# A change to a kernel

A Trainium2 kernel in raw Bass. Each change is traced through the code before it is run; then its result is given, and at the end why.

## The inputs

The reference program's inputs, by name, type and shape:

~~~text
L0_attn_x: float32 [2, 2048, 256]
L0_attn_means: float32 [8, 256]
L0_attn_prompt_weight: float32 [16, 256]
L0_attn_x_proj_weight: float32 [64, 256]
L0_attn_dt_projs_weight: float32 [256, 32]
L0_attn_dt_projs_bias: float32 [256]
L0_attn_A_logs: float32 [256, 16]
L0_attn_Ds: float32 [256]
L0_ffn_w_gate: float32 [256, 8]
L0_ffn_w1: float32 [8, 256, 512]
L0_ffn_w3: float32 [8, 256, 512]
L0_ffn_w2: float32 [8, 512, 256]
~~~

## The kernel

This version passes the check below. Parts that the changes do not touch are left out, as marked.

~~~python
from contextlib import ExitStack
import concourse.bass as bass
from concourse import mybir
F32 = mybir.dt.float32
U32 = mybir.dt.uint32
I32 = mybir.dt.int32
ALU = mybir.AluOpType
ACT = mybir.ActivationFunctionType
AX = mybir.AxisListType.X
P = 128
BATCH, LEN, D = 2, 2048, 256
TOK = BATCH * LEN
NT = TOK // P
KC = D // P
NB = 8
NS, DTR = 16, 32
NX = DTR + 2 * NS
E, H = 8, 512
HC = H // P
ROWW = D + 2
FT = (2 * TOK) // P + E - 1
FTP = FT + 1
CH = 512
NCH = TOK // CH
CPB = LEN // CH
TPC = CH // P
DG = 32
G = D // DG
NH = 4
RING = 4
SPI = G
REST = range(SPI * NCH + 1, FT)
CONST_LOADS = 12
EPS_LN, EPS_NORM = 1e-5, 1e-12
BIG = 3.0e38
def program(nc, x_in, means_in, prompt_in, xproj_in, dtw_in, dtb_in, alog_in, ds_in, gate_in, w1_in, w3_in, w2_in, out):
    with ExitStack() as ctx:
        def sb(name, shape, dt=F32):
            return ctx.enter_context(nc.sbuf_tensor(name, shape, dt))
        def sem(name):
            return ctx.enter_context(nc.semaphore(name))
        def dram(name, shape):
            return nc.dram_tensor(name, shape, F32, kind="Internal").ap()
        xs_d = dram("xs_d", [TOK, ROWW])
        xe_d = dram("xe_d", [FTP * P, ROWW])
        bc_d = dram("bc_d", [NCH, 2 * NS, CH])
        dd_d = dram("dd_d", [NCH * D, 2 * CH])
# ... lines 48 to 57 left out
        row = w2x[:, :].rearrange("p (t c) -> p t c", c=ROWW)
# ... lines 59 to 69 left out
        meta = sb("meta", [P, SPI, 2])
        etab = sb("etab", [1, FTP], I32)
        pool = sb("pool", [P, 5128])
        xr = pool[:, 0:512].rearrange("p (s c) -> p s c", s=2)
# ... lines 74 to 76 left out
        ye = pool[:, 2560:3072].rearrange("p (s c) -> p s c", s=2)
        flat = ring[:, :, :, :].rearrange("p a b c -> p (a b c)")
        def prep_buffers(v, el1, osort):
            return dict(xsr=v[:, 0:TPC * ROWW].rearrange("p (t c) -> p t c", c=ROWW),
                        xd=v[:, 2056:2568], el=[v[:, 2568:3080], el1],
                        dd=[v[:, 3080 + 1024 * h:4104 + 1024 * h].rearrange("p (k c) -> p k c", k=2) for h in range(KC)],
                        osort=osort)
# ... lines 84 to 96 left out
        pos_a = sb("pos_a", [P, NT], U32)
# ... lines 98 to 102 left out
        def cut(n, parts=P):
            r = room[0] if room[0][1] + n <= room[0][2] else room[1]
            a = r[1]
            r[1] += n
            assert r[1] <= r[2]
            return r[0][0:parts, a:a + n]
        xnT = cut(2 * KC * CH).rearrange("p (s k c) -> p s k c", s=2, k=KC)
        lg = cut(NT * 16).rearrange("p (t c) -> p t c", c=16)
        pad = cut(2 * ROWW).rearrange("p (s c) -> p s c", s=2)
        dsb = cut(D)
        ones = cut(2 * NB * NT)
        tri = cut(P)
# ... lines 115 to 125 left out
        mk = cut(2 * NT * NB).rearrange("p (a t k) -> p a t k", a=2, k=NB)
        o1 = cut(NT * NB).rearrange("p (t k) -> p t k", k=NB)
        o2 = cut(NT * NB).rearrange("p (t k) -> p t k", k=NB)
        sc = cut(NT * NB).rearrange("p (t k) -> p t k", k=NB)
        l2 = cut(NT * NB).rearrange("p (t k) -> p t k", k=NB)
        eq = cut(NT * NB).rearrange("p (t k) -> p t k", k=NB)
        mx = cut(NT)
        m1 = cut(NT)
        m2 = cut(NT)
        mn8 = cut(NT)
        pr = cut(NT)
        cn = cut(2 * NT * NB)
        cs = cut(2 * NT * NB)
        ex = cut(2 * NT * NB)
        adr = cut(2 * NT * NB).rearrange("p (a t k) -> p a t k", a=2, k=NB)
# ... lines 141 to 144 left out
        posf = cut(NT)
# ... lines 146 to 163 left out
        def ps(name, cols):
            return ctx.enter_context(nc.psum_tensor(name, [P, cols], F32))
        pb = ps("pb", 1024)
# ... lines 167 to 170 left out
        py = ps("py", 512)
# ... lines 172 to 184 left out
        S = {n: sem(n) for n in names}
        x_sem = [S["x_in0"], S["x_in1"]]
        dd_in = [S["dd_in0"], S["dd_in1"]]
        xr_in = [S["xr_in0"], S["xr_in1"]]
        block = ctx.enter_context(nc.Block())
        def apart(eng):
            eng.sem_inc(S["passed"], 1)
        def unit_index(chunk, g):
            return chunk * G + g
        @block.sync
        def _(sp):
# ... lines 196 to 213 left out
            def load_sorted(c):
                sp.wait_ge(S[f"xs_put{c // CPB}"], 16 * NT // BATCH)
                if c >= 2:
                    sp.wait_ge(S["pr_tr"], c - 1)
                    sp.wait_ge(S["pr_ids"], c - 1)
                sp.dma_start(prep[c % 2]["xsr"], xs_v[c]).then_inc(S[f"xs_in{c % 2}"], 16)
            load_sorted(0)
            acc_v = acc_d.rearrange("(q j p) d -> q p j d", p=P, j=TPC)
# ... lines 222 to 224 left out
            def store_dd(c):
                for h in range(KC):
                    sp.wait_ge(S["pr_du"], KC * c + h + 1)
                    sp.dma_start(dd_d[D * c + P * h:D * c + P * h + P, :],
                                 prep[c % 2]["dd"][h].rearrange("p k c -> p (k c)")).then_inc(S[f"dd_put{c % 2}{h}"], 16)
            def load_dd(c, g):
                if not (isinstance(c, int) and c == 0 and g < 2):
                    sp.wait_ge(S["exp_done"], unit_index(c, g) - 1)
                    apart(sp)
                    sp.wait_ge(S["dbu_done"], 2 * (unit_index(c, g) - 1))
                apart(sp)
                for q in range(P // DG):
                    sp.dma_start(dd[DG * q:DG * q + DG, g % 2, :, :].rearrange("p k c -> p (k c)"),
                                 dd_d[bass.ds(unit_index(c, g) * DG, DG), :]).then_inc(dd_in[g % 2], 16)
            def load_bc(c, parity):
                for q in range(P // DG):
                    for r in range(2):
                        n = r * NS + NH * q
                        src = bc_d[bass.ds(c, 1), n:n + NH, :].rearrange("o n c -> o (n c)").to_broadcast([DG, NH * CH])
                        sp.dma_start(bc[DG * q:DG * q + DG, parity, r, :, :] if isinstance(parity, int) else
                                     bc[DG * q:DG * q + DG, bass.ds(parity, 1), r, :, :], src).then_inc(S["bc_in"], 16)
            def load_w2():
                sp.wait_ge(S["xe_put1"], 16 * NT)
                sp.wait_ge(S["xe_put2"], 16 * NT)
                for e in range(E):
                    sp.dma_start(w2[:, e * HC * D:(e + 1) * HC * D].rearrange("p (k d) -> p k d", k=HC),
                                 w2_in[e].rearrange("(k p) d -> p k d", p=P)).then_inc(S["w2_in"], 16)
            sp.wait_ge(S["acc_put"], 16 * NCH)
            load_sorted(1)
            load_sorted(2)
            for c in range(NCH):
                if c + 3 < NCH:
                    load_sorted(c + 3)
                store_dd(c)
                if c == NCH - 2:
                    sp.wait_ge(S["bc_put0"], 16 * NCH // 2)
                    load_bc(0, 0)
                    for h in range(KC):
                        sp.wait_ge(S[f"dd_put0{h}"], 16 * (NCH // 2 - 1))
                    load_dd(0, 0)
                    load_dd(0, 1)
            load_w2()
            for n in range(KC * 2):
                sp.wait_ge(S[f"dd_put{n // 2}{n % 2}"], 16 * NCH // 2)
            for n in range(2):
                sp.wait_ge(S[f"bc_put{n}"], 16 * NCH // 2)
            xe_v = xe_d.rearrange("(t p) c -> t p c", p=P)
            def load_tile(j, parity, slot):
                v = xe_v[bass.ds(j, 1), :, :].rearrange("o p c -> (o p) c")
                sp.dma_start(xr[:, parity, :], v[:, 0:D]).then_inc(xr_in[parity], 16)
                sp.dma_start(meta[:, slot, :], v[:, D:ROWW]).then_inc(xr_in[parity], 16)
            sp.wait_ge(S["pr_du"], KC * NCH)
            load_tile(0, 0, 0)
            load_tile(1, 1, 1)
            def turn(c):
                for s in range(SPI):
                    if not (isinstance(c, int) and s < 2):
                        load_dd(c, s)
                    if s == 3:
                        if not isinstance(c, int):
                            sp.wait_ge(S["hc_done"], G * c)
                            apart(sp)
                        sp.wait_ge(S["bc_in"], 128 * (c + 1))
                        if not isinstance(c, int):
                            apart(sp)
                        load_bc((c + 1) % NCH, (c + 1) % 2)
                    j = SPI * c + 1 + s
                    sp.wait_ge(S["xtr_done"], j)
                    if not isinstance(c, int):
                        apart(sp)
                    load_tile(j + 1, s % 2, (s + 2) % SPI)
            turn(0)
            with sp.Fori(1, NCH) as c:
                turn(c)
            for j in REST:
                if j + 1 < FT:
                    sp.wait_ge(S["xtr_done"], j)
                    load_tile(j + 1, (j + 1) % 2, (j + 1) % SPI)
            def load_part(dst, src):
                for q in range(NCH):
                    part = slice(TPC * D * q, TPC * D * q + TPC * D)
                    sp.dma_start(dst[:, part], src.rearrange("(p r) d -> p (r d)", p=P)[:, part]).then_inc(S[f"parts_in{q}"], 16)
            sp.wait_ge(S["sum_done"], G * NCH)
            sp.wait_ge(S["yb_put"], 16 * (TPC * NCH + 1))
# ... lines 309 to 312 left out
            for q in range(NCH):
                part = slice(TPC * D * q, TPC * D * q + TPC * D)
                for dst, src in ((w1, y_d[0:TOK, :]), (w3, y_d[TOK:2 * TOK, :])):
                    sp.dma_start(dst[:, part], src.rearrange("(p r) d -> p (r d)", p=P)[:, part]).then_inc(S[f"parts_in{q}"], 16)
            for q in range(NCH):
                sp.wait_ge(S["out_ready"], 2 * q + 2)
# ... lines 319 to 323 left out
        def _(po):
            po.memset(ident[:, :], 0.0).then_inc(S["pool_step"], 1)
            po.memset(fold[:, :], 0.0).then_inc(S["pool_step"], 1)
            po.memset(tri, 1.0).then_inc(S["pool_step"], 1)
            po.wait_ge(S["pool_step"], 3)
            po.affine_select(out=ident[:, :], in_=ident[:, :], compare_op=ALU.not_equal, fill=1.0, base=0,
                             pattern=[[-1, P]], channel_multiplier=1).then_inc(S["pool_const"], 1)
            for q in range(P // DG):
                po.affine_select(out=fold[:, :], in_=fold[:, :], compare_op=ALU.not_equal, fill=1.0, base=-DG * q,
                                 pattern=[[-1, DG]], channel_multiplier=1).then_inc(S["pool_step"], 1)
                po.wait_ge(S["pool_step"], 4 + q)
            po.affine_select(out=tri, in_=tri, compare_op=ALU.is_gt, fill=0.0, base=0,
                             pattern=[[1, P]], channel_multiplier=-1).then_inc(S["pool_const"], 1)
            po.iota(row_u.bitcast(I32)[:, :, D:D + 1], [[P, NT], [0, 1]], base=0, channel_multiplier=1).then_inc(S["pool_const"], 1)
            po.iota(pad.bitcast(I32)[:, :, D:D + 1], [[P, 2], [0, 1]], base=2 * TOK, channel_multiplier=1).then_inc(S["pad_ready"], 1)
            po.iota(km8, [[1, NB]], base=-NB, channel_multiplier=0, allow_small_or_imprecise_dtypes=True).then_inc(S["pool_const"], 1)
            po.iota(jt, [[1, FTP]], base=0, channel_multiplier=0, allow_small_or_imprecise_dtypes=True).then_inc(S["pool_const"], 1)
            po.iota(c512, [[CH, NCH]], base=0, channel_multiplier=0, allow_small_or_imprecise_dtypes=True).then_inc(S["pool_const"], 1)
            po.iota(iota512[:, :], [[1, CH]], base=0, channel_multiplier=0, allow_small_or_imprecise_dtypes=True).then_inc(S["pool_const"], 1)
            def scatter(dst, index, t, done):
                po.indirect_dma_start(dst[:, :], bass.IndirectOffsetOnAxis(ap=index[:, t:t + 1], axis=0),
                                      row[:, t, :], None).then_inc(done, 16)
            po.wait_ge(S["pad_ready"], 3)
            for at, end, name in ((0, 32, "yb_put"), (32, 80, "ye_put0"), (80, P, "ye_put1")):
                po.dma_start(y_d[2 * TOK + at:2 * TOK + end, :], pad[at:end, 0, 0:D]).then_inc(S[name], 16)
            po.wait_ge(S["pos_ready"], 1)
            po.wait_ge(S["probs_ready"], 1)
            po.wait_ge(S["ln_rows"], NT)
            po.wait_ge(S["pool_const"], 3)
            for t in range(NT):
                scatter(xs_d, pos_a, t, S[f"xs_put{t // (NT // BATCH)}"])
            po.wait_ge(S["ffn_pos_ready"], 1)
            po.wait_ge(S["pad_put"], 32)
            for t in range(NT):
                scatter(xe_d, pos_1, t, S["xe_put1"])
            po.wait_ge(S["xe_put1"], 16 * NT)
            po.wait_ge(S["xs_put0"], 16 * NT // BATCH)
            po.wait_ge(S["xs_put1"], 16 * NT // BATCH)
            po.tensor_copy(row[:, :, D + 1], prob2[:, :]).then_inc(S["pool_const"], 1)
            po.iota(row_u.bitcast(I32)[:, :, D:D + 1], [[P, NT], [0, 1]], base=TOK, channel_multiplier=1).then_inc(S["pool_const"], 1)
            po.wait_ge(S["pool_const"], 9)
            for t in range(NT):
                scatter(xe_d, pos_2, t, S["xe_put2"])
            def put_expert(j, slot, parity):
                po.wait_ge(S["ye_done"], j + 2)
                apart(po)
                po.indirect_dma_start(y_d[:, :], bass.IndirectOffsetOnAxis(ap=meta.bitcast(U32)[:, slot, 0:1], axis=0),
                                      ye[:, parity, :], None).then_inc(S[f"ye_put{parity}"], 16)
            def add_scan(c, n):
                po.wait_ge(S["yb_done"], c + 1)
                apart(po)
                po.indirect_dma_start(acc_d[:, :], bass.IndirectOffsetOnAxis(ap=idb[:, n:n + 1], axis=0), yb[:, n, :], None,
                                      compute_op=ALU.add).then_inc(S["yb_put"], 16)
            po.wait_ge(S["acc_put"], 16 * NCH)
            po.wait_ge(S["yb_put"], 16)
            def turn(c):
                for s in range(SPI):
                    po.wait_ge(S["h_ready"], unit_index(c, s) + 1)
                    if isinstance(c, int):
                        c_rows = bc[:, 0, 1, :, :].rearrange("p n c -> p (n c)")
                    else:
                        apart(po)
                        c_rows = bc[:, bass.ds(c % 2, 1), 1, :, :].rearrange("p o n c -> p (o n c)")
                    r = ring[:, s % RING, :, :].rearrange("p n c -> p (n c)")
                    po.tensor_tensor(r, r, c_rows, ALU.mult).then_inc(S["hc_done"], 1)
                    if s in (3, 4, 5, 6) and not isinstance(c, int):
                        add_scan(c - 1, s - 3)
                    put_expert(SPI * c + s, s, s % 2)
# ... lines 392 to 405 left out
        def _(ac):
# ... lines 407 to 445 left out
            def take_u(c):
                ac.wait_ge(S["pr_tr"], c + 1)
                if c >= 3:
                    ac.wait_ge(S["pr_x"], c - 2)
                    ac.wait_ge(S["pr_du"], KC * (c - 2))
                for k in range(KC):
                    ac.copy(ut[c % 3][:, k, :], rows_ps[c % 2][k]).then_inc(S["pr_ut"], 1)
            def take_x(c):
                xd = prep[c % 2]["xd"]
                ac.wait_ge(S["pr_x"], c + 1)
                if c >= 2:
                    ac.wait_ge(S[f"bc_put{c % 2}"], 16 * (c // 2))
                    ac.wait_ge(S["pr_dp"], KC * (c - 1))
                ac.copy(xd[0:NX, :], x_ps[c % 2][0:NX, :]).then_inc(S["pr_xd"], 1)
                ac.wait_ge(S["pr_xd"], c + 1)
                ac.dma_start(bc_d[c], xd[DTR:NX, :]).then_inc(S[f"bc_put{c % 2}"], 16)
            def softplus_abs(c):
                for h in range(KC):
                    ac.wait_ge(S["pr_dp"], KC * c + h + 1)
                    if c >= 2:
                        ac.wait_ge(S["pr_de"], KC * (c - 2) + h + 1)
                    ac.activation(prep[c % 2]["el"][h], delta_ps[h][:, :], ACT.Abs, bias=dtb[:, h:h + 1]).then_inc(S["pr_ab"], 1)
            def softplus_exp(c):
                for h in range(KC):
                    e = prep[c % 2]["el"][h]
                    ac.wait_ge(S["pr_ab"], KC * c + h + 1)
                    ac.activation(e, e, ACT.Exp, scale=-1.0).then_inc(S["pr_ex"], 1)
            def softplus_ln(c):
                for h in range(KC):
                    e = prep[c % 2]["el"][h]
                    ac.wait_ge(S["pr_ex"], KC * c + h + 1)
                    ac.activation(e, e, ACT.Ln, bias=1.0).then_inc(S["pr_ln"], 1)
            def exps(c, g):
                u = unit_index(c, g)
                ac.wait_ge(dd_in[g % 2], 64 * (c * (G // 2) + g // 2 + 1))
                if not (isinstance(c, int) and c == 0 and g < RING):
                    ac.wait_ge(S["sum_done"], u - RING + 1)
                for n in range(NH):
                    ins = ac.activation(ring[:, g % RING, n, :], dd[:, g % 2, 0, :], ACT.Exp,
                                        scale=aneg[:, NH * g + n:NH * g + n + 1])
                ins.then_inc(S["exp_done"], 1)
            def take_y(c, g, last=False):
                u = unit_index(c, g)
                ac.wait_ge(S["ytr_done"], u + 1)
                if not last:
                    ac.wait_ge(S["sum_done"], u + 2)
                if g == 0 and not (isinstance(c, int) and c == 0):
                    ac.wait_ge(S["yb_done"], c)
                ac.copy(ya[:, :, DG * g:DG * g + DG], pz[:, 384:512].rearrange("p (j d) -> p j d", j=TPC)).then_inc(S["ya_done"], 1)
            def hand_over(c):
                ac.wait_ge(S["ya_done"], G * (c + 1))
                ac.wait_ge(S["yb_put"], 64 * c + 16)
                ac.copy(idb[:, :], ids[:, c * TPC:c * TPC + TPC] if isinstance(c, int) else ids[:, bass.ds(c * TPC, TPC)]).then_inc(S["idb_done"], 1)
                ac.wait_ge(S["idb_done"], c + 1)
                ac.copy(yb[:, :, :].rearrange("p t c -> p (t c)"), ya[:, :, :].rearrange("p t c -> p (t c)")).then_inc(S["yb_done"], 1)
            def take_sum(c, g):
                u = unit_index(c, g)
                ac.wait_ge(S["sum_done"], u + 1)
                if not (isinstance(c, int) and c == 0 and g == 0):
                    ac.wait_ge(S["ytr_done"], u)
                ac.copy(y1[:, :], pz[:, 256:384]).then_inc(S["y1_done"], 1)
# ... lines 507 to 516 left out
            ac.wait_ge(S["aneg_exp"], 2)
            def evac_xt(j, parity):
                ac.wait_ge(S["xtr_done"], j + 1)
                ac.copy(xt[:, parity, :], pt[:, 0:D]).then_inc(S["xt_done"], 1)
            def tanh(j, parity):
                ac.wait_ge(S["a_done"], j + 1)
                ac.activation(sg[:, parity, :], fa[parity][:, :], ACT.Tanh, scale=0.5).then_inc(S["tanh_done"], 1)
            def evac_ht(j):
                ac.wait_ge(S["htr_done"], j + 1)
                ac.copy(ht, pt[:, :]).then_inc(S["ht_done"], 1)
            def evac_y(j, parity, slot, before):
                ac.wait_ge(S["w2_done"], j + 1)
                ac.wait_ge(S[f"ye_put{parity}"], before)
                ac.activation(ye[:, parity, :], py[:, 0:D], ACT.Copy, scale=meta[:, slot, 1:2]).then_inc(S["ye_done"], 1)
            ac.sem_inc(S["ye_done"], 1)
            evac_xt(0, 0)
            tanh(0, 0)
            evac_xt(1, 1)
            for h in range(KC):
                ac.wait_ge(S[f"dd_put1{h}"], 16 * NCH // 2)
            def take_units(c, k):
                if k >= 3:
                    take_y(c, k - 3)
                elif not (isinstance(c, int) and c == 0):
                    take_y(c - 1, k + G - 3, last=(isinstance(c, int) and k == 2))
                if k >= 2:
                    if not (isinstance(c, int) and c == NCH):
                        take_sum(c, k - 2)
                elif not (isinstance(c, int) and c == 0):
                    take_sum(c - 1, k + G - 2)
            def turn(c):
                for s in range(SPI):
                    j = SPI * c + 1 + s
                    tanh(j, (s + 1) % 2)
                    evac_ht(j - 1)
                    take_units(c, s)
                    ac.wait_ge(S["b_done"], j)
                    evac_xt(j + 1, s % 2)
                    exps(c, s)
                    if s == 2 and not isinstance(c, int):
                        hand_over(c - 1)
                    evac_y(j - 1, s % 2, s, 16 * (SPI // 2 * c + s // 2 + 1))
# ... lines 559 to 575 left out
        def _(ve):
            chained = [0]
            def link(ins, base=0):
                chained[0] += 1
                ins.then_inc(S["chain"], 1)
                ve.wait_ge(S["chain"], base + chained[0])
# ... lines 582 to 596 left out
            LN_LINKS = 16
            with ve.Fori(0, NCH // 2) as i:
                base = i * LN_LINKS
                for h in range(2):
# ... lines 601 to 620 left out
                    for t in range(TPC):
                        ve.tensor_scalar(row[:, bass.ds(q4 + t, 1), 0:D].rearrange("p o d -> p (o d)"), x_t[t],
                                         mv[:, t, 0:1], rs[:, t:t + 1], ALU.subtract, ALU.mult).then_inc(S["ln_rows"], 1)
            assert chained[0] - before_ln == LN_LINKS
            chained[0] = before_ln + LN_LINKS * (NCH // 2)
            ve.wait_ge(S["ln_rows"], NT)
            ve.engine_nop().then_inc(S["sqrt_v"], 1)
            def over_k(v):
                return v.rearrange("p (t o) -> p t o", o=1).to_broadcast([P, NT, NB])
            def over_t(v):
                return v.rearrange("p (o k) -> p o k", o=1).to_broadcast([P, NT, NB])
            def first_largest(src, top, onehot):
                link(ve.tensor_reduce(top, src, AX, ALU.max))
                link(ve.tensor_tensor(eq, src, over_k(top), ALU.is_equal))
                link(ve.tensor_tensor(eq, eq, over_t(km8), ALU.mult))
                link(ve.tensor_reduce(mn8, eq, AX, ALU.min))
                link(ve.tensor_tensor(onehot, over_t(km8), over_k(mn8), ALU.is_equal))
            ve.wait_ge(S["ln_mm"], NCH + 2)
            ve.wait_ge(S["pool_const"], 7)
            link(ve.tensor_copy(lg.rearrange("p t c -> p (t c)"), py[:, :]))
            first_largest(lg[:, :, NB:2 * NB], m1, o1)
            link(ve.scalar_tensor_tensor(l2, o1, -BIG, lg[:, :, NB:2 * NB], ALU.mult, ALU.add))
            first_largest(l2, m2, o2)
            ve.tensor_tensor(pr, m2, m1, ALU.subtract).then_inc(S["gap_ready"], 1)
            link(ve.tensor_tensor(mk[:, 1, :, :], o1, o2, ALU.add))
            ve.wait_ge(S["sqrt_done"], 1)
            link(ve.tensor_tensor(rn, rn, rstd, ALU.mult))
            link(ve.tensor_scalar(rn, rn, EPS_NORM, None, ALU.max))
            link(ve.reciprocal(rn, rn))
            link(ve.tensor_tensor(sc, lg[:, :, 0:NB], over_k(rn), ALU.mult))
            first_largest(sc, mx, mk[:, 0, :, :])
            ve.engine_nop().then_inc(S["masks_ready"], 1)
            ve.wait_ge(S["exp_gap"], 1)
            link(ve.tensor_scalar(mx, pr, 1.0, None, ALU.add))
            link(ve.reciprocal(mx, mx))
            ve.tensor_copy(row[:, :, D + 1], mx).then_inc(S["probs_ready"], 1)
            ve.tensor_tensor(prob2[:, :], pr, mx, ALU.mult).then_inc(S["probs_ready"], 1)
            half = NT * NB
            ranks, totals = pb[:, 0:2 * half], pb[:, 2 * half:4 * half]
            by_i = dict(b=BATCH, k=NB)
            def tiles_last(v, kind):
                return v[:, 0:half].rearrange("p (b k i) -> p b k i", **by_i) if kind == 0 else \
                    v[:, half:2 * half].rearrange("p (k i) -> p k i", k=NB)
            ve.wait_ge(S["ranks_ready"], 1)
            ve.tensor_copy(tiles_last(cn, 0), totals[:, 0:half].rearrange("p (b i k) -> p b k i", **by_i))
            link(ve.tensor_copy(tiles_last(cn, 1), totals[:, half:2 * half].rearrange("p (i k) -> p k i", k=NB)))
            for a in (0, half):
                ins = ve.tensor_tensor_scan(cs[:, a:a + half], ones[:, 0:half], cn[:, a:a + half], 0.0, ALU.mult, ALU.add)
            link(ins)
            link(ve.tensor_tensor(ex, cs, cn, ALU.subtract))
            link(ve.tensor_tensor(adr[:, 0, :, :].rearrange("p (b i) k -> p b i k", b=BATCH),
                                  ranks[:, 0:half].rearrange("p (b i k) -> p b i k", **by_i),
                                  ex[:, 0:half].rearrange("p (b k i) -> p b i k", **by_i), ALU.add))
            link(ve.tensor_tensor(adr[:, 0, :, :], adr[:, 0, :, :], mk[:, 0, :, :], ALU.mult))
            link(ve.tensor_reduce(posf, adr[:, 0, :, :], AX, ALU.add))
            ve.tensor_copy(pos_a[:, :], posf).then_inc(S["pos_ready"], 1)
            start = tiles_last(ex, 1)[:, :, 0]
            link(ve.tensor_tensor(tl, tiles_last(cs, 1)[:, :, NT - 1], start, ALU.subtract))
            link(ve.tensor_scalar(tli.bitcast(I32), tl, float(P - 1), None, ALU.add))
# ... lines 680 to 683 left out
            link(ve.scalar_tensor_tensor(off, off, float(P), start, ALU.mult, ALU.subtract))
            link(ve.tensor_tensor(tiles_last(ex, 1), tiles_last(ex, 1),
                                  off.rearrange("p (k o) -> p k o", o=1).to_broadcast([P, NB, NT]), ALU.add))
            link(ve.tensor_tensor(adr[:, 1, :, :], ranks[:, half:2 * half].rearrange("p (i k) -> p i k", k=NB),
                                  ex[:, half:2 * half].rearrange("p (k i) -> p i k", k=NB), ALU.add))
            for onehot, pos in ((o1, pos_1), (o2, pos_2)):
                link(ve.tensor_tensor(eq, adr[:, 1, :, :], onehot, ALU.mult))
                link(ve.tensor_reduce(posf, eq, AX, ALU.add))
                link(ve.tensor_copy(pos[:, :], posf))
            ve.engine_nop().then_inc(S["ffn_pos_ready"], 1)
            last = NB - 1
            link(ve.tensor_tensor(ge[:, :, 0:last], jt.rearrange("p (j o) -> p j o", o=1).to_broadcast([1, FTP, last]),
# ... lines 696 to 705 left out
            def cluster_rows(c):
                if c >= 2:
                    ve.wait_ge(S["pr_x"], c - 1)
                if c:
                    ve.wait_ge(S["pr_os"], c)
                osort = prep[c % 2]["osort"]
                link(ve.tensor_scalar(over, iota512[:, :], hi_c[:, c:c + 1], None, ALU.is_ge))
                ve.scalar_tensor_tensor(osort, iota512[:, :], lo_c[:, c:c + 1], over, ALU.is_ge, ALU.subtract).then_inc(S["pr_os"], 1)
# ... lines 714 to 727 left out
            def take_ids(c):
                ve.wait_ge(S[f"xs_in{c % 2}"], 16 * (c // 2 + 1))
                ve.tensor_copy(ids[:, TPC * c:TPC * c + TPC], prep[c % 2]["xsr"].bitcast(U32)[:, :, D]).then_inc(S["pr_ids"], 1)
# ... lines 731 to 750 left out
                    ve.tensor_tensor(du, delta, ut[c % 3][:, h, :], ALU.mult).then_inc(S["pr_du"], 1)
# ... lines 752 to 775 left out
            def silu(j, parity):
                ve.wait_ge(S["tanh_done"], j + 1)
                s = sg[:, parity, :]
                ve.scalar_tensor_tensor(s, s, 1.0, fa[parity][:, :], ALU.add, ALU.mult).then_inc(S["s1_done"], 1)
                ve.wait_ge(S["s1_done"], j + 1)
                ve.wait_ge(S["b_done"], j + 1)
                ve.scalar_tensor_tensor(s, s, 0.5, fb[0][:, :], ALU.mult, ALU.mult).then_inc(S["silu_done"], 1)
            silu(0, 0)
            def turn(c):
                if not isinstance(c, int):
                    ve.wait_ge(S["h_ready"], G * c)
                    ve.tensor_scalar(state[:, :], state[:, :], keep[:, bass.ds(c, 1)], None, ALU.mult).then_inc(S["keep_done"], 1)
                    ve.wait_ge(S["keep_done"], c)
                ve.wait_ge(S["bc_in"], 128 * (c + 1))
                for s in range(SPI):
                    silu(SPI * c + 1 + s, (s + 1) % 2)
                    unit(c, s, c % 2)
# ... lines 793 to 804 left out
        def _(pe):
# ... lines 806 to 817 left out
            for k in range(KC):
                ins = pe.matmul(py[0:NB, 0:NS], mT[:, k, :], pT[:, k, :], start=(k == 0), stop=(k == KC - 1))
            ins.then_inc(S["ln_mm"], 2)
            pe.wait_ge(S["cp_ready"], 1)
            def turn_tokens(q):
                h = q % 2
                if q > 1:
                    pe.wait_ge(S["ln_ev"], 2 * (q - 1))
                for t in range(TPC):
                    pe.wait_ge(S["ln_rows"], TPC * q + t + 1)
                    for k, dst in enumerate((fa[h], fb[h])):
                        ins = pe.transpose(dst[:, P * t:P * t + P], row[:, TPC * q + t, P * k:P * k + P], ident[:, :])
                ins.then_inc(S["ln_tr"], 1)
            turn_tokens(0)
            for q in range(NCH):
# ... lines 833 to 835 left out
                for t in range(TPC):
                    col = 16 * (TPC * q + t)
                    for k in range(KC):
                        ins = pe.matmul(py[:, col:col + 16], xnT[:, q % 2, k, P * t:P * t + P], wg[:, k, :],
                                        start=(k == 0), stop=(k == KC - 1))
                ins.then_inc(S["ln_mm"], 1)
            pe.wait_ge(S["masks_ready"], 1)
            pe.wait_ge(S["pool_const"], 2)
            masks = mk.rearrange("p a t k -> p (a t k)")
            pe.matmul(pb[:, 0:512], tri, masks, start=True, stop=True)
            pe.matmul(pb[:, 512:1024], ones[:, 0:P], masks, start=True, stop=True).then_inc(S["ranks_ready"], 1)
            def turn_rows(c):
                pe.wait_ge(S[f"xs_in{c % 2}"], 16 * (c // 2 + 1))
                if c == 0:
                    pe.wait_ge(S["ln_ev"], 2 * NCH)
                elif c == 1:
                    pe.wait_ge(S["ffn_pos_ready"], 1)
                else:
                    pe.wait_ge(S["pr_ut"], KC * (c - 1))
                for t in range(TPC):
                    for k in range(KC):
                        ins = pe.transpose(rows_ps[c % 2][k][:, P * t:P * t + P], prep[c % 2]["xsr"][:, t, P * k:P * k + P],
                                           ident[:, :])
                ins.then_inc(S["pr_tr"], 1)
            def project(c):
                buf = prep[c % 2]
                pe.wait_ge(S["pr_ut"], KC * (c + 1))
                pe.wait_ge(S["pr_os"], c + 1)
                if c >= 2:
                    pe.wait_ge(S["pr_xd"], c - 1)
                x_out = x_ps[c % 2][0:NX, :]
                for k in range(KC):
                    pe.matmul(x_out, xprojT[:, k, :], ut[c % 3][:, k, :], start=(k == 0), stop=False)
                pe.matmul(x_out, cpT[:, :], buf["osort"], start=False, stop=True).then_inc(S["pr_x"], 1)
            def project_delta(c):
                pe.wait_ge(S["pr_xd"], c + 1)
                for h in range(KC):
                    if c:
                        pe.wait_ge(S["pr_re"], KC * (c - 1) + h + 1)
                    dst = delta_ps[h]
                    pe.matmul(dst[:, :], dtwT[:, P * h:P * h + P], prep[c % 2]["xd"][0:DTR, :], start=True,
                              stop=True).then_inc(S["pr_dp"], 1)
            def fold_states(c, g):
                u = unit_index(c, g)
                pe.wait_ge(S["hc_done"], u + 1)
                if not (isinstance(c, int) and c == 0 and g == 0):
                    pe.wait_ge(S["y1_done"], u)
                for n in range(NH):
                    for q in range(TPC):
                        ins = pe.matmul(pz[DG * q:DG * q + DG, 256:384], fold[:, :], ring[:, g % RING, n, P * q:P * q + P],
                                        start=(n == 0), stop=(n == NH - 1), tile_position=(0, DG * q))
                ins.then_inc(S["sum_done"], 1)
            def turn_y(c, g):
                u = unit_index(c, g)
                pe.wait_ge(S["y1_done"], u + 1)
                if not (isinstance(c, int) and c == 0 and g == 0):
                    pe.wait_ge(S["ya_done"], u)
                pe.transpose(pz[:, 384:512], y1[:, :], ident[:, :]).then_inc(S["ytr_done"], 1)
            turn_rows(0)
            for c in range(NCH):
                project(c)
                project_delta(c)
                if c + 1 < NCH:
                    turn_rows(c + 1)
            def turn_x(j, parity, landed):
                pe.wait_ge(xr_in[parity], landed)
                for k in range(KC):
                    ins = pe.transpose(pt[:, P * k:P * k + P], xr[:, parity, P * k:P * k + P], ident[:, :])
                ins.then_inc(S["xtr_done"], 1)
            def expert_of(j):
                apart(pe)
                return pe.value_load(etab[0:1, bass.ds(j, 1)], min_val=0, max_val=E - 1)
            def up(j, parity, e):
                pe.wait_ge(S["xt_done"], j + 1)
                for w, dst, done in ((w1, fa[parity], S["a_done"]), (w3, fb[0], S["b_done"])):
                    if w is w3 and not (isinstance(j, int) and j == 0):
                        pe.wait_ge(S["silu_done"], j)
                    for k in range(KC):
                        ins = pe.matmul(dst[:, :], xt[:, parity, P * k:P * k + P],
                                        w[:, bass.ds(e * (KC * H) + H * k, H)], start=(k == 0), stop=(k == KC - 1))
                    ins.then_inc(done, 1)
            def turn_h(j, parity):
                pe.wait_ge(S["silu_done"], j + 1)
                for k in range(HC):
                    ins = pe.transpose(pt[:, P * k:P * k + P], sg[:, parity, P * k:P * k + P], ident[:, :])
                ins.then_inc(S["htr_done"], 1)
            def down(j, e):
                pe.wait_ge(S["ht_done"], j + 1)
                for k in range(HC):
                    ins = pe.matmul(py[:, 0:D], ht[:, P * k:P * k + P],
                                    w2[:, bass.ds(e * (HC * D) + D * k, D)], start=(k == 0), stop=(k == HC - 1))
                ins.then_inc(S["w2_done"], 1)
# ... lines 928 to 934 left out
            def fold_units(c, k):
                if k >= 3:
                    turn_y(c, k - 3)
                elif not (isinstance(c, int) and c == 0):
                    turn_y(c - 1, k + G - 3)
                if k >= 2:
                    if not (isinstance(c, int) and c == NCH):
                        fold_states(c, k - 2)
                elif not (isinstance(c, int) and c == 0):
                    fold_states(c - 1, k + G - 2)
            def turn(c):
                e_down, e_up = expert_of(SPI * c), expert_of(SPI * c + 1)
                for s in range(SPI):
                    j = SPI * c + 1 + s
                    up(j, (s + 1) % 2, e_up)
                    e_next = expert_of(j + 1) if s + 1 < SPI else None
                    turn_h(j - 1, s % 2)
                    fold_units(c, s)
                    pe.wait_ge(S["ht_done"], j)
                    turn_x(j + 1, s % 2, 32 * (SPI // 2 * c + (s + 2) // 2 + 1))
                    pe.wait_ge(S["ye_done"], j)
                    down(j - 1, e_down)
                    e_down, e_up = e_up, e_next
# ... lines 958 to 977 left out
_INS = ["L0_attn_x", "L0_attn_means", "L0_attn_prompt_weight", "L0_attn_x_proj_weight", "L0_attn_dt_projs_weight",
        "L0_attn_dt_projs_bias", "L0_attn_A_logs", "L0_attn_Ds", "L0_ffn_w_gate", "L0_ffn_w1", "L0_ffn_w3", "L0_ffn_w2"]
_OUTS = [((BATCH, LEN, D), "float32")]
def kernel(**inputs):
# ... lines 982 to 987 left out
    for name in _INS:
        a = _np.ascontiguousarray(inputs[name])
        arrays[f"in_{name}_dram"] = a
        args.append(nc.dram_tensor(f"in_{name}_dram", a.shape, _mybir.dt.from_np(a.dtype), kind="ExternalInput").ap())
    for i, (shape, dtype) in enumerate(_OUTS):
        dt = _mybir.dt.from_np(_np.dtype(dtype))
        args.append(nc.dram_tensor(f"out_{i}_dram", shape, dt, kind="ExternalOutput").ap())
# ... lines 995 to 999 left out
~~~

## The check

Each version is built for the chip and then run in the instruction-level simulator with its race detector on. The run must end, and the outputs must be finite and agree with the reference within bounds. A version can fail by a data race, a semaphore race, a deadlock, NaN or inf, wrong values, a read of memory that it has not written, or a refusal by the build. The simulator fills memory that was never written with NaN and refuses most reads of bytes that still belong to an earlier tile.

## Change 1, to the kernel above

~~~diff
--- before.py
+++ after.py
@@ -41,7 +41,7 @@
             return ctx.enter_context(nc.semaphore(name))
         def dram(name, shape):
             return nc.dram_tensor(name, shape, F32, kind="Internal").ap()
-        xs_d = dram("xs_d", [TOK, ROWW])
+        xs_d = dram("xs_d", [TOK, D + 1])
         xe_d = dram("xe_d", [FTP * P, ROWW])
         bc_d = dram("bc_d", [NCH, 2 * NS, CH])
         dd_d = dram("dd_d", [NCH * D, 2 * CH])
@@ -77,7 +77,7 @@
         ye = pool[:, 2560:3072].rearrange("p (s c) -> p s c", s=2)
         flat = ring[:, :, :, :].rearrange("p a b c -> p (a b c)")
         def prep_buffers(v, el1, osort):
-            return dict(xsr=v[:, 0:TPC * ROWW].rearrange("p (t c) -> p t c", c=ROWW),
+            return dict(xsr=v[:, 0:TPC * (D + 1)].rearrange("p (t c) -> p t c", c=D + 1),
                         xd=v[:, 2056:2568], el=[v[:, 2568:3080], el1],
                         dd=[v[:, 3080 + 1024 * h:4104 + 1024 * h].rearrange("p (k c) -> p k c", k=2) for h in range(KC)],
                         osort=osort)
@@ -236,46 +236,49 @@
                 for q in range(P // DG):
                     sp.dma_start(dd[DG * q:DG * q + DG, g % 2, :, :].rearrange("p k c -> p (k c)"),
                                  dd_d[bass.ds(unit_index(c, g) * DG, DG), :]).then_inc(dd_in[g % 2], 16)
-            def load_bc(c, parity):
-                for q in range(P // DG):
+            def load_bc(c, parity, quarters=range(P // DG)):
+                for q in quarters:
                     for r in range(2):
                         n = r * NS + NH * q
                         src = bc_d[bass.ds(c, 1), n:n + NH, :].rearrange("o n c -> o (n c)").to_broadcast([DG, NH * CH])
                         sp.dma_start(bc[DG * q:DG * q + DG, parity, r, :, :] if isinstance(parity, int) else
                                      bc[DG * q:DG * q + DG, bass.ds(parity, 1), r, :, :], src).then_inc(S["bc_in"], 16)
             def load_w2():
-                sp.wait_ge(S["xe_put1"], 16 * NT)
-                sp.wait_ge(S["xe_put2"], 16 * NT)
                 for e in range(E):
                     sp.dma_start(w2[:, e * HC * D:(e + 1) * HC * D].rearrange("p (k d) -> p k d", k=HC),
                                  w2_in[e].rearrange("(k p) d -> p k d", p=P)).then_inc(S["w2_in"], 16)
             sp.wait_ge(S["acc_put"], 16 * NCH)
             load_sorted(1)
+            xe_v = xe_d.rearrange("(t p) c -> t p c", p=P)
+            def load_tile(j, parity, slot):
+                v = xe_v[bass.ds(j, 1), :, :].rearrange("o p c -> (o p) c")
+                sp.dma_start(xr[:, parity, :], v[:, 0:D]).then_inc(xr_in[parity], 16)
+                sp.dma_start(meta[:, slot, :], v[:, D:ROWW]).then_inc(xr_in[parity], 16)
             load_sorted(2)
             for c in range(NCH):
                 if c + 3 < NCH:
                     load_sorted(c + 3)
                 store_dd(c)
-                if c == NCH - 2:
-                    sp.wait_ge(S["bc_put0"], 16 * NCH // 2)
+                if c == 2:
+                    sp.wait_ge(S["bc_put0"], 16)
                     load_bc(0, 0)
+                if c == 3:
                     for h in range(KC):
-                        sp.wait_ge(S[f"dd_put0{h}"], 16 * (NCH // 2 - 1))
+                        sp.wait_ge(S[f"dd_put0{h}"], 16)
                     load_dd(0, 0)
                     load_dd(0, 1)
-            load_w2()
+                if c == NCH - 2:
+                    sp.wait_ge(S["pr_tr"], NCH - 1)
+                    sp.wait_ge(S["pr_ids"], NCH - 1)
+                    sp.wait_ge(S["xe_put1"], 16 * NT)
+                    sp.wait_ge(S["xe_put2"], 16 * NT)
+                    load_tile(0, 0, 0)
+                    load_tile(1, 1, 1)
+                    load_w2()
             for n in range(KC * 2):
                 sp.wait_ge(S[f"dd_put{n // 2}{n % 2}"], 16 * NCH // 2)
             for n in range(2):
                 sp.wait_ge(S[f"bc_put{n}"], 16 * NCH // 2)
-            xe_v = xe_d.rearrange("(t p) c -> t p c", p=P)
-            def load_tile(j, parity, slot):
-                v = xe_v[bass.ds(j, 1), :, :].rearrange("o p c -> (o p) c")
-                sp.dma_start(xr[:, parity, :], v[:, 0:D]).then_inc(xr_in[parity], 16)
-                sp.dma_start(meta[:, slot, :], v[:, D:ROWW]).then_inc(xr_in[parity], 16)
-            sp.wait_ge(S["pr_du"], KC * NCH)
-            load_tile(0, 0, 0)
-            load_tile(1, 1, 1)
             def turn(c):
                 for s in range(SPI):
                     if not (isinstance(c, int) and s < 2):
@@ -287,12 +290,13 @@
                         sp.wait_ge(S["bc_in"], 128 * (c + 1))
                         if not isinstance(c, int):
                             apart(sp)
-                        load_bc((c + 1) % NCH, (c + 1) % 2)
                     j = SPI * c + 1 + s
                     sp.wait_ge(S["xtr_done"], j)
                     if not isinstance(c, int):
                         apart(sp)
                     load_tile(j + 1, s % 2, (s + 2) % SPI)
+                    if 3 <= s < 3 + P // DG:
+                        load_bc((c + 1) % NCH, (c + 1) % 2, [s - 3])
             turn(0)
             with sp.Fori(1, NCH) as c:
                 turn(c)
@@ -342,17 +346,17 @@
             po.iota(iota512[:, :], [[1, CH]], base=0, channel_multiplier=0, allow_small_or_imprecise_dtypes=True).then_inc(S["pool_const"], 1)
             def scatter(dst, index, t, done):
                 po.indirect_dma_start(dst[:, :], bass.IndirectOffsetOnAxis(ap=index[:, t:t + 1], axis=0),
-                                      row[:, t, :], None).then_inc(done, 16)
+                                      row[:, t, 0:dst.shape[1]], None).then_inc(done, 16)
             po.wait_ge(S["pad_ready"], 3)
             for at, end, name in ((0, 32, "yb_put"), (32, 80, "ye_put0"), (80, P, "ye_put1")):
                 po.dma_start(y_d[2 * TOK + at:2 * TOK + end, :], pad[at:end, 0, 0:D]).then_inc(S[name], 16)
             po.wait_ge(S["pos_ready"], 1)
-            po.wait_ge(S["probs_ready"], 1)
             po.wait_ge(S["ln_rows"], NT)
             po.wait_ge(S["pool_const"], 3)
             for t in range(NT):
                 scatter(xs_d, pos_a, t, S[f"xs_put{t // (NT // BATCH)}"])
             po.wait_ge(S["ffn_pos_ready"], 1)
+            po.wait_ge(S["probs_ready"], 2)
             po.wait_ge(S["pad_put"], 32)
             for t in range(NT):
                 scatter(xe_d, pos_1, t, S["xe_put1"])
@@ -528,12 +532,14 @@
                 ac.wait_ge(S["w2_done"], j + 1)
                 ac.wait_ge(S[f"ye_put{parity}"], before)
                 ac.activation(ye[:, parity, :], py[:, 0:D], ACT.Copy, scale=meta[:, slot, 1:2]).then_inc(S["ye_done"], 1)
+            for n in range(2):
+                ac.wait_ge(S[f"bc_put{n}"], 16 * NCH // 2)
+                for h in range(KC):
+                    ac.wait_ge(S[f"dd_put{n}{h}"], 16 * NCH // 2)
             ac.sem_inc(S["ye_done"], 1)
             evac_xt(0, 0)
             tanh(0, 0)
             evac_xt(1, 1)
-            for h in range(KC):
-                ac.wait_ge(S[f"dd_put1{h}"], 16 * NCH // 2)
             def take_units(c, k):
                 if k >= 3:
                     take_y(c, k - 3)
@@ -638,11 +644,6 @@
             ve.wait_ge(S["ln_mm"], NCH + 2)
             ve.wait_ge(S["pool_const"], 7)
             link(ve.tensor_copy(lg.rearrange("p t c -> p (t c)"), py[:, :]))
-            first_largest(lg[:, :, NB:2 * NB], m1, o1)
-            link(ve.scalar_tensor_tensor(l2, o1, -BIG, lg[:, :, NB:2 * NB], ALU.mult, ALU.add))
-            first_largest(l2, m2, o2)
-            ve.tensor_tensor(pr, m2, m1, ALU.subtract).then_inc(S["gap_ready"], 1)
-            link(ve.tensor_tensor(mk[:, 1, :, :], o1, o2, ALU.add))
             ve.wait_ge(S["sqrt_done"], 1)
             link(ve.tensor_tensor(rn, rn, rstd, ALU.mult))
             link(ve.tensor_scalar(rn, rn, EPS_NORM, None, ALU.max))
@@ -650,30 +651,37 @@
             link(ve.tensor_tensor(sc, lg[:, :, 0:NB], over_k(rn), ALU.mult))
             first_largest(sc, mx, mk[:, 0, :, :])
             ve.engine_nop().then_inc(S["masks_ready"], 1)
+            first_largest(lg[:, :, NB:2 * NB], m1, o1)
+            link(ve.scalar_tensor_tensor(l2, o1, -BIG, lg[:, :, NB:2 * NB], ALU.mult, ALU.add))
+            half = NT * NB
+            by_i = dict(b=BATCH, k=NB)
+            def tiles_last(v, kind):
+                return v[:, 0:half].rearrange("p (b k i) -> p b k i", **by_i) if kind == 0 else \
+                    v[:, half:2 * half].rearrange("p (k i) -> p k i", k=NB)
+            def running_sum(a):
+                link(ve.tensor_tensor_scan(cs[:, a:a + half], ones[:, 0:half], cn[:, a:a + half], 0.0, ALU.mult, ALU.add))
+                link(ve.tensor_tensor(ex[:, a:a + half], cs[:, a:a + half], cn[:, a:a + half], ALU.subtract))
+            ve.wait_ge(S["ranks_ready"], 1)
+            link(ve.tensor_copy(tiles_last(cn, 0), pb[:, half:2 * half].rearrange("p (b i k) -> p b k i", **by_i)))
+            running_sum(0)
+            link(ve.tensor_tensor(adr[:, 0, :, :].rearrange("p (b i) k -> p b i k", b=BATCH),
+                                  pb[:, 0:half].rearrange("p (b i k) -> p b i k", **by_i),
+                                  ex[:, 0:half].rearrange("p (b k i) -> p b i k", **by_i), ALU.add))
+            link(ve.tensor_tensor(adr[:, 0, :, :], adr[:, 0, :, :], mk[:, 0, :, :], ALU.mult))
+            link(ve.tensor_reduce(posf, adr[:, 0, :, :], AX, ALU.add))
+            ve.tensor_copy(pos_a[:, :], posf).then_inc(S["pos_ready"], 1)
+            first_largest(l2, m2, o2)
+            ve.tensor_tensor(pr, m2, m1, ALU.subtract).then_inc(S["gap_ready"], 1)
+            link(ve.tensor_tensor(mk[:, 1, :, :], o1, o2, ALU.add))
+            ve.engine_nop().then_inc(S["masks_ready"], 1)
             ve.wait_ge(S["exp_gap"], 1)
             link(ve.tensor_scalar(mx, pr, 1.0, None, ALU.add))
             link(ve.reciprocal(mx, mx))
             ve.tensor_copy(row[:, :, D + 1], mx).then_inc(S["probs_ready"], 1)
             ve.tensor_tensor(prob2[:, :], pr, mx, ALU.mult).then_inc(S["probs_ready"], 1)
-            half = NT * NB
-            ranks, totals = pb[:, 0:2 * half], pb[:, 2 * half:4 * half]
-            by_i = dict(b=BATCH, k=NB)
-            def tiles_last(v, kind):
-                return v[:, 0:half].rearrange("p (b k i) -> p b k i", **by_i) if kind == 0 else \
-                    v[:, half:2 * half].rearrange("p (k i) -> p k i", k=NB)
-            ve.wait_ge(S["ranks_ready"], 1)
-            ve.tensor_copy(tiles_last(cn, 0), totals[:, 0:half].rearrange("p (b i k) -> p b k i", **by_i))
-            link(ve.tensor_copy(tiles_last(cn, 1), totals[:, half:2 * half].rearrange("p (i k) -> p k i", k=NB)))
-            for a in (0, half):
-                ins = ve.tensor_tensor_scan(cs[:, a:a + half], ones[:, 0:half], cn[:, a:a + half], 0.0, ALU.mult, ALU.add)
-            link(ins)
-            link(ve.tensor_tensor(ex, cs, cn, ALU.subtract))
-            link(ve.tensor_tensor(adr[:, 0, :, :].rearrange("p (b i) k -> p b i k", b=BATCH),
-                                  ranks[:, 0:half].rearrange("p (b i k) -> p b i k", **by_i),
-                                  ex[:, 0:half].rearrange("p (b k i) -> p b i k", **by_i), ALU.add))
-            link(ve.tensor_tensor(adr[:, 0, :, :], adr[:, 0, :, :], mk[:, 0, :, :], ALU.mult))
-            link(ve.tensor_reduce(posf, adr[:, 0, :, :], AX, ALU.add))
-            ve.tensor_copy(pos_a[:, :], posf).then_inc(S["pos_ready"], 1)
+            ve.wait_ge(S["ranks_ready"], 2)
+            link(ve.tensor_copy(tiles_last(cn, 1), pb[:, 3 * half:4 * half].rearrange("p (i k) -> p k i", k=NB)))
+            running_sum(half)
             start = tiles_last(ex, 1)[:, :, 0]
             link(ve.tensor_tensor(tl, tiles_last(cs, 1)[:, :, NT - 1], start, ALU.subtract))
             link(ve.tensor_scalar(tli.bitcast(I32), tl, float(P - 1), None, ALU.add))
@@ -684,7 +692,7 @@
             link(ve.scalar_tensor_tensor(off, off, float(P), start, ALU.mult, ALU.subtract))
             link(ve.tensor_tensor(tiles_last(ex, 1), tiles_last(ex, 1),
                                   off.rearrange("p (k o) -> p k o", o=1).to_broadcast([P, NB, NT]), ALU.add))
-            link(ve.tensor_tensor(adr[:, 1, :, :], ranks[:, half:2 * half].rearrange("p (i k) -> p i k", k=NB),
+            link(ve.tensor_tensor(adr[:, 1, :, :], pb[:, 2 * half:3 * half].rearrange("p (i k) -> p i k", k=NB),
                                   ex[:, half:2 * half].rearrange("p (k i) -> p i k", k=NB), ALU.add))
             for onehot, pos in ((o1, pos_1), (o2, pos_2)):
                 link(ve.tensor_tensor(eq, adr[:, 1, :, :], onehot, ALU.mult))
@@ -839,11 +847,13 @@
                         ins = pe.matmul(py[:, col:col + 16], xnT[:, q % 2, k, P * t:P * t + P], wg[:, k, :],
                                         start=(k == 0), stop=(k == KC - 1))
                 ins.then_inc(S["ln_mm"], 1)
-            pe.wait_ge(S["masks_ready"], 1)
             pe.wait_ge(S["pool_const"], 2)
-            masks = mk.rearrange("p a t k -> p (a t k)")
-            pe.matmul(pb[:, 0:512], tri, masks, start=True, stop=True)
-            pe.matmul(pb[:, 512:1024], ones[:, 0:P], masks, start=True, stop=True).then_inc(S["ranks_ready"], 1)
+            for kind in range(2):
+                pe.wait_ge(S["masks_ready"], kind + 1)
+                masks = mk[:, kind, :, :].rearrange("p t k -> p (t k)")
+                pe.matmul(pb[:, 512 * kind:512 * kind + 256], tri, masks, start=True, stop=True)
+                pe.matmul(pb[:, 512 * kind + 256:512 * kind + 512], ones[:, 0:P], masks, start=True,
+                          stop=True).then_inc(S["ranks_ready"], 1)
             def turn_rows(c):
                 pe.wait_ge(S[f"xs_in{c % 2}"], 16 * (c // 2 + 1))
                 if c == 0:
@@ -894,9 +904,11 @@
             turn_rows(0)
             for c in range(NCH):
                 project(c)
+                if 0 < c < NCH - 1:
+                    turn_rows(c + 1)
                 project_delta(c)
-                if c + 1 < NCH:
-                    turn_rows(c + 1)
+                if c == 0:
+                    turn_rows(1)
             def turn_x(j, parity, landed):
                 pe.wait_ge(xr_in[parity], landed)
                 for k in range(KC):
~~~

### Trace

**Step 1, hunks.**
- `xs_d` narrows to `D + 1` = 257 columns, and the `xsr` view likewise.
- SP: `load_bc` takes quarters. First `bc` load moves to c == 2, first `dd` loads to c == 3, tiles 0 and 1 and `load_w2` to c == 6. The `pr_du` wait goes.
- SP `turn`: `bc` quarters spread over s = 3..6, after `load_tile`.
- Pool: `scatter` width follows `dst`; the `probs_ready` wait moves and becomes 2.
- ACT: waits on every `bc_put`/`dd_put` before `ye_done`.
- VE: cluster ranking before the second top choice; `pb` re-laid by kind.
- PE: two rank pairs with `masks_ready` 1 and 2; `turn_rows(c + 1)` before `project_delta(c)` for 0 < c < 7.

**Step 2, row width.** `xsr` takes 4 × 257 = 1028 columns, below `xd` at 2056. `take_ids` reads column D = 256, the last one. `turn_rows` reads up to 256. `scatter` sends `row[:, t, 0:257]` to `xs_d` and 258 columns to `xe_d`, matching each destination. `xs_v` is defined in left-out lines; its load target is `[P, 4, 257]`, and nothing printed fixes its width at 258.

**Step 3, `probs_ready`.** Does VE's write of `row[:, :, D + 1]` now race with the `xs_d` scatter? The scatter reads columns 0..256 and the write hits 257, so the bytes are disjoint. The `xe_d` scatter reads 257 after `po.wait_ge(S["probs_ready"], 2)`; both increments come from VE. The later overwrite with `prob2` still follows the `xe_put1` and both `xs_put` waits.

**Step 4, `pb`.** half = 32 × 8 = 256. Kind 0: ranks in 0:256, totals in 256:512, one 2 KiB bank. Kind 1: 512:768 and 768:1024, the next bank. VE reads `pb[:, half:2 * half]` and `pb[:, 0:half]` for kind 0, `3 * half:4 * half` and `2 * half:3 * half` for kind 1, which agrees. The totals matmul with `start=True` shares a bank with the finished ranks. The Trainium skill's PSUM page says such a start clears written-bits over the bank, not data, and the ranks never accumulate again, so they survive. PE may write the second bank while VE reads the first: different banks. `ranks_ready` sits on the second matmul of each pair, and matmuls complete in order.

**Step 5, VE order.** `first_largest(sc, mx, mk0)` runs, then `masks_ready` 1, then `o1`, `l2`. PE reads `mk[:, 0]` while VE later writes `mk[:, 1]`: disjoint. `eq` and `mn8` are reused in linked order. `running_sum(0)` links scan then subtract; `running_sum(half)` the same after `ranks_ready` 2. `posf` is copied to `pos_a` before its reuse, with linked operations between. `mx` is last read in the `sc` pass before `1 + pr` overwrites it.

Is there a cycle? VE waits `ranks_ready` 1, which needs `masks_ready` 1 only. `masks_ready` 2 comes before the wait for `ranks_ready` 2. `gap_ready` now comes after the `sqrt_done` wait; ACT's order between its square root and that exponent is left out (407 to 445), so a cycle there cannot be shown.

**Step 6, PE reorder.** `turn_rows(c + 1)` waits `pr_ut` ≥ 2c, so `take_u(c - 1)` has emptied that `rows_ps` parity. Its data: `load_sorted(4)` is issued by SP at c = 1 after `store_dd(0)`, which needs `project_delta(0)`; `turn_rows(4)` comes after `project_delta(2)`. For chunk 7, `load_sorted(7)` follows `store_dd(3)` and `turn_rows(7)` follows `project_delta(5)`. `turn_rows(1)` keeps its place. No cycle.

**Step 7, early `bc` and `dd`.** At c == 2 SP waits `bc_put0` ≥ 16. Can chunk 2's store help to reach 16? `take_x(2)` waits `bc_put0` ≥ 16 before its copy, so chunk 0's increments come first. At c == 3 SP waits `dd_put00` and `dd_put01` ≥ 16 with chunk 2's store already issued. That store waits `pr_du` 5 and 6; whether VE first waits for chunk 0's store lies in left-out lines (731 to 750). The old wait for 48 with chunk 6's store in flight needed the same ordering, and it passed the race check. The data, `bc_d[0]` and `dd_d` rows 0 to 63, are chunk 0's. Where `bc` and `dd` sit relative to scratch is left out.

**Step 8, early tiles.** At c == 6, `load_tile` writes `xr` = `pool[:, 0:512]`, inside a prep buffer's `xsr` (pool's 5128 columns match its extent). Does a reader remain? `pr_tr` ≥ 7 and `pr_ids` ≥ 7 cover chunks 0 to 6, so buffer 0 is free. This closes if pool is buffer 0; the list is left out, so the mapping is unproved. `xe_put1` and `xe_put2` at 512 cover the `xe_d` rows and the scatters' reads of `row` under `w2`, so `load_w2` is ordered behind those too; `row` uses 32 × 258 columns of `w2x`.

SP holds `store_dd(7)` behind these waits; Pool's scatters need nothing from it, so nothing hangs.

**Step 9, lost `pr_du` wait.** PE's `turn_x(0)` no longer gets `pr_du` 16 through `xr_in`; its own waits before it writes `pt` lie in left-out lines (928 to 934). If `pt` shared a bank with `delta_ps`, ACT and VE reads of chunk 7 would have to be complete first. If it shared with `rows_ps` or `x_ps`, the waits `pr_ut` 16 and `pr_xd` 8 already passed. The bank map is left out (167 to 184), so this stays open. The other phase-two writers go through `evac_xt(0)` and `tanh(0)`, behind ACT's waits for all `bc_put` and `dd_put` = 64, which include `pr_du` 16. `ye`, `ht`, `sg` and `ring` are therefore gated.

**Step 10, `bc` quarters.** Each turn issues 4 × 2 DMAs, 128 in all. At s == 3 SP has seen `bc_in` ≥ 128(c + 1) and `hc_done` ≥ 8c, so chunk c − 1's parity is free and counts do not mix. For c = 0 the target is parity 1; for c = 7 it reloads parity 0, whose chunk 6 is finished by `hc_done` 56. The last quarter waits `xtr_done` 8c + 7, given by `turn_x(8c + 6)` in PE's s = 4 of the same turn, so VE's wait for 128(c + 2) is reached.

**Step 11, weighing.** No printed line gives a fault. The riskiest new access is the `load_tile` into `pool` while chunk 7 is in preparation, closed by `sp.wait_ge(S["pr_tr"], NCH - 1)` and the `pr_ids` wait beside it. The residue is hidden aliasing of `pt`, `bc` or `dd`, which would show as a race. The forecast is a pass.

Verdict before the run: it passes the check (chance of passing: 73 in 100).

### Result

The version passed the check.

## Why change 1 passed

A near version failed with a data race:

~~~text
RaceCondition: Single-core race (core 0)
WRITE(pool) without proper synchronization with prior op READ(pool) that updates bc_put0 to 64, but this WRITE only waited on bc_put0 >= 48. The prior op is SDMA packets on HWDGE queue of Activation (qActDynamicHW) engines 0,1,2,3,4,5,6,7,8,9,10,11,12,13,14,15 (#18 on engine 0).
Prior Instruction I-1508 : ACT DMACopy wait:S[pr_xd]>=7 out=[dt.float32@bc_d_set+98304:[[512, 32], [1, 512]]] in=[dt.float32@pool_set+166152:[[5128, 32], [1, 512]]] queue=qActDynamicHW mode=Copy oob_is_err=True cce_op=AluOpType.bypass single_packet=False ant_dge_precooked=True  update:S[bc_put0]+=16
[cut]
~~~

From that version to this one:

~~~diff
--- before.py
+++ after.py
@@ -533,10 +533,12 @@
                 ac.wait_ge(S[f"ye_put{parity}"], before)
                 ac.activation(ye[:, parity, :], py[:, 0:D], ACT.Copy, scale=meta[:, slot, 1:2]).then_inc(S["ye_done"], 1)
+            for n in range(2):
+                ac.wait_ge(S[f"bc_put{n}"], 16 * NCH // 2)
+                for h in range(KC):
+                    ac.wait_ge(S[f"dd_put{n}{h}"], 16 * NCH // 2)
             ac.sem_inc(S["ye_done"], 1)
             evac_xt(0, 0)
             tanh(0, 0)
             evac_xt(1, 1)
-            for h in range(KC):
-                ac.wait_ge(S[f"dd_put1{h}"], 16 * NCH // 2)
             def take_units(c, k):
                 if k >= 3:
~~~

The easiest place to break it was the start of the tile phase. `xr` and `ye` are cut from `pool`, and `pool` is also preparation buffer 0. The message shows this: 32 × 5128 + 2056 = 166152 is `xd[DTR:NX, :]` in a row of 5128. Its output offset 98304 = 6 × 32 × 512 is `bc_d[6]`.

In the passing kernel, SP waited for `bc_put0` and `bc_put1` at 64 before `load_tile(0, 0, 0)`. Everything fed through `xr_in`, `xtr_done` and `evac_xt` inherited that order. Change 1 issues the tile loads at c == 6, ahead of those SP waits, so the chain no longer carries it.

The near version left ACT with only the `dd_put1` waits, placed after `evac_xt(1, 1)`. The reported write to `pool` had seen `bc_put0 >= 48`, the value `take_x(6)` waits for, while chunk 6's store, which raises the count to 64, could still be reading `xd`. The writer is cut from the message; it is likely one of ACT's first tile-phase writes.

This version puts `ac.wait_ge(S[f"bc_put{n}"], 16 * NCH // 2)` and all four `dd_put` waits before `evac_xt(0, 0)`. The deciding rule, from the message and the Trainium skill's DMA page: having issued a DMA does not show an engine that its read is over; waiting for its full completion count does.

On a chip. No chip run of this version is shown, and a pass in the simulator leaves that open.

The trace in hindsight. Step 9 decided it: it put ACT's `bc_put` and `dd_put` waits at 64 ahead of `evac_xt(0)` and `tanh(0)`, the gate the near version lacks. Step 11 ranked the `xr` load, closed by `pr_tr` and `pr_ids`, above it.

Step 4 is false in "PE may write the second bank while VE reads the first": `masks_ready` reaches 2 only after VE's linked kind-0 reads of `pb`, so the two cannot overlap.

Step 8 is too wide in "so buffer 0 is free": `pr_tr` and `pr_ids` cover only the readers of its `xsr`, where `xr` lies. The near version's message shows that chunk 6's store could still be reading `xd` of the same buffer.

Steps 2, 5, 7, 8 and 9 rested partly on left-out lines. The message's offset settles Step 8's doubt that `pool` is buffer 0. The pass shows no conflict reported over `pt`, `bc`, `dd` or the square-root order in the simulator; the bank map itself stays unprinted.

To carry over. When loads move ahead of a wait that also ordered later writers of an aliased buffer, list every DMA still reading that buffer and check that each new first writer of the bytes it reads waits for its full completion count, itself or through a chain of waits.
